# A change to a kernel

A Trainium2 kernel in raw Bass. Each change is traced through the code before it is run; then its result is given, and at the end why.

## The inputs

The reference program's inputs, by name, type and shape:

~~~text
x: float32 [64, 128, 128]
ctx_1024: float32 [64, 120, 128]
mask_1x1xSxS2_ik0: int32 [1, 1, 128, 120]
L0_attn_in_proj: float32 [128, 64]
L0_attn_out_proj: float32 [64, 128]
L0_attn_frequencies: float32 [64]
L0_attn_decays: float32 [64]
L0_attn_ss_W: float32 [128, 128]
L0_attn_ss_b: float32 [128]
L0_attn_gate_W: float32 [128, 128]
L0_attn_gate_b: float32 [128]
L0_attn_fin_W: float32 [128, 128]
L0_attn_fin_b: float32 [128]
L0_xattn_w_q: float32 [128, 128]
L0_xattn_b_q: float32 [128]
L0_xattn_w_k: float32 [128, 128]
L0_xattn_b_k: float32 [128]
L0_xattn_w_v: float32 [128, 128]
L0_xattn_b_v: float32 [128]
L0_xattn_w_o: float32 [128, 128]
L0_xattn_b_o: float32 [128]
L0_ffn_U1: float32 [128, 32]
L0_ffn_V1: float32 [32, 512]
L0_ffn_b1: float32 [512]
L0_ffn_U2: float32 [512, 32]
L0_ffn_V2: float32 [32, 128]
L0_ffn_b2: float32 [128]
L1_attn_W: float32 [128, 128]
L1_attn_b: float32 [128]
L1_xattn_Wq: float32 [128, 128]
L1_xattn_bq: float32 [128]
L1_xattn_Wk: float32 [128, 128]
L1_xattn_bk: float32 [128]
L1_xattn_Wv: float32 [128, 128]
L1_xattn_bv: float32 [128]
L1_xattn_Wo: float32 [128, 128]
L1_xattn_bo: float32 [128]
L1_xattn_gamma: float32 [128]
L1_xattn_beta: float32 [128]
L1_ffn_w_gate: float32 [352, 128]
L1_ffn_w_up: float32 [352, 128]
L1_ffn_w_down: float32 [128, 352]
~~~

## The kernel

This version passes the check below. Parts that the changes do not touch are left out, as marked.

~~~python
import math
from contextlib import ExitStack
import concourse.bass as bass
from concourse import mybir
ALU = mybir.AluOpType
ACT = mybir.ActivationFunctionType
AX = mybir.AxisListType
F32 = mybir.dt.float32
BF16 = mybir.dt.bfloat16
I32 = mybir.dt.int32
P = 128
B, L, D = 64, 128, 128
LC = 120
GB = 4
G = B // GB
W = GB * P
WC = GB * LC
NH, HD = 16, 8
# ... lines 19 to 22 left out
QB = 16
CH = 4
CG = 8
# ... lines 26 to 30 left out
    def runs(self, lag):
        return self.looped or 0 <= self.t - lag < self.total
    def item(self, lag):
        return self.t - lag
    def slot(self, lag, n=2):
        return (self.phase - lag) % n
    def reused(self, lag, n=2):
        return self.looped or self.t - lag >= n
def pipeline(eng, total, lags, step, unroll=2, depth=2):
    start = -(-(lags + depth) // unroll) * unroll
    for t in range(start):
        step(Step(t, t, total, False))
    with eng.Fori(start, total - unroll + 1, unroll) as i:
        for u in range(unroll):
            step(Step(i + u, u, total, True))
    for t in range(total, total + lags):
        step(Step(t, t, total, False))
def held(eng, sem, value):
    eng.wait_ge(sem, value)
    eng.sem_inc(PASSED[0], 1)
PASSED = []
class Norm:
    def __init__(self, c, name, lag, count=GB):
        self.lag = lag
        self.st = c.sb(name + "_st", [P, 2, GB, 6])
# ... lines 56 to 66 stand in the diff
        if s.reused(lag):
            dve.wait_ge(self.normed, GB * (g - 1))
        for b in range(GB):
            dve.bn_stats(self.st[:, k, b, :], x[:, b, :]).then_inc(self.stats_done, 1)
        held(dve, self.stats_done, GB * (g + 1))
        for b in range(GB):
            dve.bn_aggr(self.mv[:, k, b, :], self.st[:, k, b, :]).then_inc(self.moments_ready, 1)
    def rstd(self, pool, s, lag):
        g, k = s.item(lag), s.slot(lag)
        held(pool, self.moments_ready, GB * (g + 1))
        pool.tensor_scalar(self.ve[:, k, :], self.mv[:, k, :, 1], EPS, None,
                           ALU.add).then_inc(self.var_eps, 1)
# ... lines 79 to 84 stand in the diff
        for b in range(GB):
            dve.tensor_scalar(out[:, b, :], x[:, b, :], self.mv[:, k, b, 0:1], self.rs[:, k, b:b + 1],
                              ALU.subtract, ALU.mult).then_inc(self.normed, 1)
# ... lines 88 to 90 left out
    def sb(self, name, shape, dt=F32):
        return self.now.enter_context(self.nc.sbuf_tensor(name, shape, dt))
    def ps(self, name, shape, dt=F32):
        return self.now.enter_context(self.nc.psum_tensor(name, shape, dt))
    def sem(self, name):
        self.sems.append(self.now.enter_context(self.nc.semaphore(name)))
        return self.sems[-1]
# ... lines 98 to 107 left out
    part, outer, (step, n) = [list(x) for x in ap.ap]
    return bass.AP(ap.tensor, ap.offset + step * (n - 1), [part, outer, [-step, n]])
def setup(c, A):
# ... lines 111 to 131 left out
    with ExitStack() as st:
# ... lines 133 to 159 left out
        decayed, phase_ready, cosine, product_ready = (c.sem("decayed"), c.sem("phase_ready"),
                                                       c.sem("cosine"), c.sem("product_ready"))
        folded, folded_copied, kernel_made = c.sem("folded"), c.sem("folded_copied"), c.sem("kernel_made")
        masks_ready, masks_turned = c.sem("masks_ready"), c.sem("masks_turned")
        quantized, turned, turned_copied = c.sem("w_quantized"), c.sem("w_turned"), c.sem("w_turned_copied")
# ... lines 165 to 188 left out
        with nc.Block() as block:
# ... lines 190 to 201 left out
            def _(act):
# ... lines 203 to 210 left out
                act.activation(cs[:], r[3][:], ACT.Sin, bias=half_pi[:, 0:1], scale=-1.0).then_inc(cosine, 1)
# ... lines 212 to 216 left out
            def _(dve):
# ... lines 218 to 224 left out
                own(dve.tensor_tensor(wk[:], inT[:], outp[:], ALU.mult))
                dve.wait_ge(decayed, 1)
                dve.tensor_scalar(dl[:], iota[:], edec[:, 0:1], -1.0, ALU.mult, ALU.mult).then_inc(phase_ready, 1)
                own(dve.tensor_scalar(fr[:], freq[:], 2.0 * math.pi, None, ALU.mult))
                own(dve.tensor_scalar(ph[:], iota[:], fr[:, 0:1], None, ALU.mult))
# ... lines 230 to 233 left out
                own(dve.tensor_scalar(turn0[:], ph[:], 1 / (2 * math.pi), magic, ALU.mult, ALU.add))
                own(dve.tensor_scalar(turn[:], turn0[:], magic, None, ALU.subtract))
                own(dve.scalar_tensor_tensor(r[0][:], turn[:], -c1, ph[:], ALU.mult, ALU.add))
                own(dve.scalar_tensor_tensor(r[1][:], turn[:], -c2, r[0][:], ALU.mult, ALU.add))
                own(dve.scalar_tensor_tensor(r[2][:], turn[:], -c3, r[1][:], ALU.mult, ALU.add))
                dve.scalar_tensor_tensor(r[3][:], r[2][:], -1.0, r[2][:], ALU.mult, ALU.max).then_inc(phase_ready, 1)
                own(dve.tensor_scalar(seen[:], mask[:], 0.0, None, ALU.not_equal))
                own(dve.reduce_max(anyq[:], seen[:], AX.X))
                own(dve.tensor_scalar(hid[:], seen[:], 1.0, -NEG, ALU.subtract, ALU.mult))
                own(dve.tensor_scalar(c.pen[:], hid[:], anyq[:, 0:1], None, ALU.mult))
# ... lines 244 to 247 left out
                dve.tensor_tensor(states[:], mag[:], cs[:], ALU.mult).then_inc(product_ready, 1)
                for t, k, rows_k, width in quant:
                    nb = width // QB
                    blk = lambda ap: ap.rearrange("p (n k) -> p n k", k=QB)
                    x = t[0:rows_k, k, :]
                    for f in fp4_steps(dve, rows_k, nb, blk(x), blk(x), q_am, q_sc, q_rs, q_a, q_e, q_m):
# ... lines 254 to 260 left out
                for i, (src, rows_k, cols_k, dst) in enumerate(moves):
                    dve.wait_ge(turned, i + 1)
                    dve.tensor_copy(dst, pq[i % 2][0:cols_k, 0:rows_k]).then_inc(turned_copied, 1)
            @block.tensor
            def _(pe):
# ... lines 266 to 274 left out
                pe.wait_ge(product_ready, 1)
                pe.matmul(pk[:, 0:L], wk[:], states[:], start=True, stop=True).then_inc(kernel_made, 1)
                pe.wait_ge(quantized, len(quant))
                for i, (src, rows_k, cols_k, dst) in enumerate(moves):
                    if i >= 2:
                        pe.wait_ge(turned_copied, i - 1)
                    pe.transpose(pq[i % 2][0:cols_k, 0:rows_k], src, c.ident[0:rows_k, 0:rows_k]).then_inc(turned, 1)
# ... lines 282 to 285 left out
def fp4_steps(dve, p, nb, x, out, am, sc, rs, a, e, m):
    n = nb * QB
    v = lambda t: t[0:p, 0:n].rearrange("p (n k) -> p n k", k=QB)
    yield dve.tensor_reduce(am[0:p, 0:nb], x, AX.X, ALU.max, apply_absolute_value=True)
    yield dve.tensor_scalar(sc[0:p, 0:nb], am[0:p, 0:nb], 1.0 / 6.0, 1e-12, ALU.mult, ALU.max)
    yield dve.reciprocal(rs[0:p, 0:nb], sc[0:p, 0:nb])
    yield dve.tensor_tensor(v(a), x, spread(rs[0:p, 0:nb], QB), ALU.mult)
    yield dve.tensor_scalar(e[0:p, 0:n].bitcast(I32), a[0:p, 0:n].bitcast(I32), 0x7F800000, None, ALU.bitwise_and)
    yield dve.tensor_scalar(m[0:p, 0:n], e[0:p, 0:n], 1.0, MAGIC, ALU.max, ALU.mult)
    yield dve.scalar_tensor_tensor(e[0:p, 0:n], a[0:p, 0:n], BELOW, m[0:p, 0:n], ALU.mult, ALU.add)
    yield dve.tensor_tensor(a[0:p, 0:n], e[0:p, 0:n], m[0:p, 0:n], ALU.subtract)
    yield dve.tensor_tensor(out, v(a), spread(sc[0:p, 0:nb], QB), ALU.mult)
def phase_gate(c, A):
    nc = c.nc
    xin, xn = c.sb("b_xin", [P, 2, GB, D]), c.sb("b_xn", [P, 2, GB, D])
# ... lines 301 to 303 left out
    ln = Norm(c, "ln0", 0)
    x_loaded = [c.sem(f"b_x_loaded{i}") for i in range(2)]
    turned, xT_ready, gate_made, gate_ready = (c.sem("b_turned"), c.sem("b_xT_ready"),
                                               c.sem("b_gate_made"), c.sem("b_gate_ready"))
    kept, stored = c.sem("b_kept"), [c.sem(f"b_stored{i}") for i in range(2)]
    LAGS = 4
    with nc.Block() as block:
        @block.sync
        def _(sp):
            def step(s):
                if s.runs(0):
                    g, k = s.item(0), s.slot(0)
# ... lines 316 to 326 stand in the diff
        def _(dve):
            def step(s):
                if s.runs(0):
                    g, k = s.item(0), s.slot(0)
                    dve.wait_ge(x_loaded[k], 8 * (g - k) + 16)
                    ln.stats(dve, s, 0, xin[:, k])
                if s.runs(1):
                    g, k = s.item(1), s.slot(1)
                    if s.reused(1):
                        dve.wait_ge(turned, g - 1)
                        dve.wait_ge(kept, g - 1)
                    ln.apply(dve, s, 1, xn[:, k], xin[:, k])
            pipeline(dve, G, LAGS, step)
        @block.gpsimd
        def _(pool):
            def step(s):
                if s.runs(0):
                    ln.rstd(pool, s, 0)
                if s.runs(1):
                    g, k = s.item(1), s.slot(1)
                    held(pool, ln.normed, GB * (g + 1))
                    pool.tensor_copy(c.u_all[:, :, bass.ds(g * GB, GB)],
                                     xn[:, k].rearrange("p b d -> p d b")).then_inc(kept, 1)
            pipeline(pool, G, LAGS, step)
        @block.tensor
        def _(pe):
            def step(s):
                if s.runs(2):
                    g, k = s.item(2), s.slot(2)
                    pe.wait_ge(ln.normed, GB * (g + 1))
                    if s.reused(2):
                        pe.wait_ge(xT_ready, g - 1)
                    for b in range(GB):
                        last = pe.transpose(psT[k][:, b * P:(b + 1) * P], xn[:, k, b, :], c.ident[:])
                    last.then_inc(turned, 1)
# ... lines 362 to 369 left out
        def _(act):
            def step(s):
                if s.runs(2):
                    g, k = s.item(2), s.slot(2)
                    act.wait_ge(turned, g + 1)
# ... lines 375 to 377 left out
                if s.runs(3):
# ... lines 379 to 382 left out
                    act.activation(gT[:, k], psG[k][:], ACT.Gelu,
                                   bias=c.col["gate_b"][:, 0:1]).then_inc(gate_ready, 1)
            pipeline(act, G, LAGS, step)
def phase_conv(c, A):
    nc = c.nc
    STEPS = D // CG
# ... lines 389 to 396 left out
    LAGS = 1
    with nc.Block() as block:
        @block.sync
        def _(sp):
            def step(s):
                if s.runs(0):
                    g, k = s.item(0), s.slot(0)
                    if s.reused(0):
# ... lines 405 to 415 stand in the diff
        def _(pool):
            def step(s):
                if s.runs(0):
# ... lines 419 to 422 left out
            pipeline(pool, STEPS, LAGS, step)
        @block.tensor
        def _(pe):
# ... lines 426 to 438 left out
            pipeline(pe, STEPS, LAGS, step)
        @block.scalar
        def _(act):
# ... lines 442 to 450 left out
            pipeline(act, STEPS, LAGS, step)
def phase_mix(c, A):
# ... lines 453 to 465 left out
    LAGS = 4
    conv_v = A["conv_s"].rearrange("b h l -> h b l")
    with nc.Block() as block:
        @block.sync
        def _(sp):
            def step(s):
# ... lines 472 to 477 left out
                    sp.dma_start(gT[:, k], A["gate_s"][:, bass.ds(g * W, W)]).then_inc(loaded[k], 16)
                if s.runs(1):
                    g, k = s.item(1), s.slot(1)
# ... lines 481 to 491 stand in the diff
        def _(pool):
            add_bias(c, pool, LAGS, 2, xr, xb, c.row["fin_b"], x_loaded, x_ready, biased)
        @block.tensor
# ... lines 495 to 513 left out
        def _(act):
            def step(s):
                if s.runs(0):
# ... lines 517 to 520 left out
                    act.activation(sT[:, k], psS[k][:], ACT.Gelu,
                                   bias=c.col["ss_b"][:, 0:1]).then_inc(ss_ready, 1)
            pipeline(act, G, LAGS, step)
        @block.vector
        def _(dve):
            def step(s):
                if s.runs(1):
# ... lines 528 to 532 left out
                    dve.tensor_tensor(pT[:, k], sT[:, k], gT[:, k], ALU.mult).then_inc(gated, 1)
# ... lines 534 to 553 left out
def phase_scores(c, A):
    nc = c.nc
    xin, xn = c.sb("e_xin", [P, 2, GB, D]), c.sb("e_xn", [P, 2, GB, D])
# ... lines 557 to 567 left out
    ln = Norm(c, "ln1", 0)
# ... lines 569 to 576 left out
    turned, xT_ready = c.sem("e_turned"), c.sem("e_xT_ready")
# ... lines 578 to 580 left out
    LAGS = 4
    UNITS = 2 * GB
    with nc.Block() as block:
        @block.sync
        def _(sp):
            sp.wait_ge(cleared, 1)
            def step(s):
                if s.runs(0):
                    g, k = s.item(0), s.slot(0)
                    if s.reused(0):
                        held(sp, ln.normed, GB * (g - 1))
# ... lines 592 to 616 stand in the diff
        @block.gpsimd
        def _(pool):
            pool.memset(kbd[:], 0.0).then_inc(cleared, 1)
# ... lines 620 to 625 stand in the diff
                        held(pool, k_placed[k], NH * 8 * (g - k))
                    pool.tensor_copy(kb[:, k], kT[:, k]).then_inc(kb_ready, 1)
                if s.runs(1):
# ... lines 629 to 635 left out
        def _(pe):
            def step(s):
                if s.runs(1):
                    g, k = s.item(1), s.slot(1)
                    pe.wait_ge(ln.normed, GB * (g + 1))
                    if s.reused(1, 1):
                        pe.wait_ge(xT_ready, g)
                    for b in range(GB):
                        last = pe.transpose(psT[:, b * P:(b + 1) * P], xn[:, k, b, :], c.ident[:])
                    last.then_inc(turned, 1)
# ... lines 646 to 683 left out
        def _(act):
            def step(s):
                if s.runs(1):
                    g, k = s.item(1), s.slot(1)
                    act.wait_ge(turned, g + 1)
# ... lines 689 to 691 left out
                if s.runs(0):
# ... lines 693 to 697 left out
                    act.activation(kT[:, k], psK[:, 0:WC], ACT.Identity,
                                   bias=c.col["bk"][:, 0:1]).then_inc(kT_ready, 1)
                if s.runs(3):
                    g, k = s.item(3), s.slot(3)
                    act.wait_ge(n_turned, g + 1)
# ... lines 703 to 708 stand in the diff
            def step(s):
                if s.runs(0):
                    g, k = s.item(0), s.slot(0)
                    dve.wait_ge(x_loaded[k], 8 * (g - k) + 16)
                    ln.stats(dve, s, 0, xin[:, k])
                if s.runs(1):
# ... lines 715 to 719 left out
                    dve.scalar_tensor_tensor(
                        qT[:, k].rearrange("p (b q) -> p b q", b=GB), psQ[:].rearrange("p (b q) -> p b q", b=GB),
                        c.col["bq"][:, 0:1], c.any_row[:].unsqueeze(1).broadcast_to([P, GB, P]),
                        ALU.add, ALU.mult).then_inc(qT_ready, 1)
                if s.runs(2):
# ... lines 725 to 727 left out
                    for b in range(GB):
                        for half in range(2):
                            dve.wait_ge(scored, UNITS * g + 2 * b + half + 1)
# ... lines 731 to 741 stand in the diff
                    if s.reused(2):
                        dve.wait_ge(n_turned, g - 1)
                    dve.tensor_copy(nmb[:, k, :, 0, :], nm[:, k]).then_inc(upper, 1)
# ... lines 745 to 754 left out
    def runs(self, lag):
        return self.s.looped or 0 <= GB * self.s.t + self.b - lag < B
    def reused(self, lag, n=2):
        return self.s.looped or GB * self.s.t + self.b - lag >= n
def phase_attend(c, A):
# ... lines 760 to 764 left out
    shift = c.sb("f_shift", [LC + 2, 2, NH, P], BF16)
# ... lines 766 to 787 left out
    LAGS = 2
# ... lines 789 to 794 left out
    with nc.Block() as block:
        @block.sync
        def _(sp):
            sp.wait_ge(cleared, 1)
            def step(s):
                for b in range(GB):
                    t = BatchStep(s, b)
                    if t.runs(0):
# ... lines 803 to 815 left out
                        sp.dma_start(shift[LC:LC + 2, r % 2],
                                     A["n_s"][bass.ds(g * P + r * 2 * NH, 2 * NH), :].rearrange(
                                         "(t h) q -> t h q", t=2)).then_inc(n_placed[r % 2], 16)
                if s.runs(1):
                    g, k = s.item(1), s.slot(1)
# ... lines 821 to 831 stand in the diff
        def _(pool):
            pool.memset(qbd[:], 0.0).then_inc(cleared, 1)
            add_bias(c, pool, LAGS, 1, xr, xb, c.row["bo"], x_loaded, x_ready, biased)
        @block.tensor
        def _(pe):
            pe.wait_ge(prepared, 7)
            def step(s):
                for b in range(GB):
                    t = BatchStep(s, b)
                    if t.runs(0):
# ... lines 842 to 852 left out
                        for half in range(2):
                            if t.reused(0, 1):
                                pe.wait_ge(exped, 2 * j + half - 1)
                            for i in range(2):
# ... lines 857 to 860 left out
                                last = pe.matmul(out, sel[:], shift[:, m, h:h + 4, :], start=False, stop=True)
# ... lines 862 to 900 left out
        def _(act):
            def step(s):
                for b in range(GB):
                    t = BatchStep(s, b)
                    if t.runs(0):
# ... lines 906 to 908 left out
                        for half in range(2):
                            act.wait_ge(scored, 2 * j + half + 1)
                            act.activation(pr[:, m, 8 * half:8 * half + 8, :].rearrange("p h q -> p (h q)"),
                                           psS[half][:].rearrange("p i q -> p (i q)"), ACT.Exp,
                                           scale=float(HD) ** -0.5).then_inc(exped, 1)
# ... lines 914 to 927 left out
        def _(dve):
# ... lines 929 to 931 left out
            for k in range(2):
# ... lines 933 to 935 left out
                dve.tensor_copy(shift[0:LC, k], c.penT[:].unsqueeze(1).broadcast_to([LC, NH, P])).then_inc(prepared, 1)
            dve.tensor_copy(sel[0:LC, :], c.identb[0:LC, 0:LC]).then_inc(prepared, 1)
            def step(s):
                for b in range(GB):
# ... lines 940 to 950 left out
                    if t.runs(2):
# ... lines 952 to 958 left out
                        dve.tensor_tensor(on[:, m, :].rearrange("p (s j d) -> p s j d", j=2, d=HD),
                                          both[:, :, 0:16].rearrange("p s (j d) -> p s j d", j=2),
                                          rd[:, m].unsqueeze(3).broadcast_to([P, SL, 2, HD]),
                                          ALU.mult).then_inc(normalized, 1)
# ... lines 963 to 971 left out
def phase_ffn(c, A):
    nc = c.nc
    xin, xn = c.sb("g_xin", [P, 2, GB, D]), c.sb("g_xn", [P, 2, GB, D])
# ... lines 975 to 979 left out
    ln = Norm(c, "ln2", 0)
# ... lines 981 to 983 left out
    turned, xT_ready, h_made, h_ready = c.sem("g_turned"), c.sem("g_xT_ready"), c.sem("g_h_made"), c.sem("g_h_ready")
    out_made, biased, x_ready = c.sem("g_out_made"), c.sem("g_biased"), c.sem("g_x_ready")
    LAGS = 4
    with nc.Block() as block:
        @block.sync
        def _(sp):
            def step(s):
                if s.runs(0):
                    g, k = s.item(0), s.slot(0)
                    if s.reused(0):
                        held(sp, ln.normed, GB * (g - 1))
                    sp.dma_start(xin[:, k], A["x2"][:, bass.ds(g * GB, GB), :]).then_inc(in_loaded[k], 16)
                if s.runs(2):
                    g, k = s.item(2), s.slot(2)
# ... lines 998 to 1008 stand in the diff
        def _(pool):
            def step(s):
                if s.runs(0):
                    ln.rstd(pool, s, 0)
# ... lines 1013 to 1021 left out
        def _(pe):
            def step(s):
                if s.runs(1):
                    g, k = s.item(1), s.slot(1)
                    pe.wait_ge(ln.normed, GB * (g + 1))
                    if s.reused(1, 1):
                        pe.wait_ge(xT_ready, g)
                    for b in range(GB):
                        last = pe.transpose(psT[:, b * P:(b + 1) * P], xn[:, k, b, :], c.ident[:])
                    last.then_inc(turned, 1)
# ... lines 1032 to 1050 left out
        def _(act):
            def step(s):
                if s.runs(1):
                    g, k = s.item(1), s.slot(1)
                    act.wait_ge(turned, g + 1)
# ... lines 1056 to 1060 left out
                    for f in range(FC):
                        act.wait_ge(h_made, FC * g + f + 1)
                        act.activation(hT[:, k, f, :], psH[f][:], ACT.Gelu_apprx_tanh,
                                       bias=c.b1[:, f:f + 1]).then_inc(h_ready, 1)
            pipeline(act, G, LAGS, step)
        @block.vector
        def _(dve):
            def step(s):
                if s.runs(0):
                    g, k = s.item(0), s.slot(0)
                    dve.wait_ge(in_loaded[k], 8 * (g - k) + 16)
                    ln.stats(dve, s, 0, xin[:, k])
                if s.runs(3):
                    add_residual(dve, s, 3, xo, psO, xb, out_made, biased, stored, x_ready)
                if s.runs(0):
                    g, k = s.item(0), s.slot(0)
                    if s.reused(0):
                        dve.wait_ge(turned, g - 1)
                    ln.apply(dve, s, 0, xn[:, k], xin[:, k])
            pipeline(dve, G, LAGS, step)
def phase_self(c, A):
    nc = c.nc
    xin, xn = c.sb("h_xin", [P, 2, GB, D]), c.sb("h_xn", [P, 2, GB, D])
# ... lines 1084 to 1093 left out
    ln = Norm(c, "ln3", 0)
# ... lines 1095 to 1097 left out
    turned, xT_ready, fT_made, fT_ready = (c.sem("h_turned"), c.sem("h_xT_ready"), c.sem("h_fT_made"),
# ... lines 1099 to 1104 left out
    LAGS = 6
    with nc.Block() as block:
        @block.sync
        def _(sp):
            def step(s):
                if s.runs(0):
                    g, k = s.item(0), s.slot(0)
# ... lines 1112 to 1127 stand in the diff
        def _(pool):
# ... lines 1129 to 1134 stand in the diff
            def step(s):
                if s.runs(1):
                    g, k = s.item(1), s.slot(1)
                    pe.wait_ge(ln.normed, GB * (g + 1))
                    if s.reused(1, 1):
                        pe.wait_ge(xT_ready, g)
                    for b in range(GB):
                        last = pe.transpose(psT[:, b * P:(b + 1) * P], xn[:, k, b, :], c.ident[:])
                    last.then_inc(turned, 1)
# ... lines 1144 to 1182 left out
        def _(act):
            def step(s):
                if s.runs(1):
                    g, k = s.item(1), s.slot(1)
                    act.wait_ge(turned, g + 1)
# ... lines 1188 to 1190 left out
                if s.runs(2):
# ... lines 1192 to 1195 left out
                    act.activation(fT[:, k], psF[:], ACT.Identity, bias=c.ab_col[:, 0:1]).then_inc(fT_ready, 1)
                if s.runs(3):
# ... lines 1198 to 1202 left out
                    for b in range(GB):
                        act.activation(ex[:, k, b, :], es[:, k, b, :], ACT.Exp, bias=nmx[:, k, b:b + 1],
                                       accum_out=den[:, k, b:b + 1]).then_inc(exped, 1)
                if s.runs(4):
                    g, k = s.item(4), s.slot(4)
                    act.wait_ge(e_turned, g + 1)
# ... lines 1209 to 1214 stand in the diff
            def step(s):
                if s.runs(0):
                    g, k = s.item(0), s.slot(0)
                    dve.wait_ge(in_loaded[k], 8 * (g - k) + 16)
                    ln.stats(dve, s, 0, xin[:, k])
# ... lines 1220 to 1226 left out
                if s.runs(5):
# ... lines 1228 to 1233 left out
                    for b in range(GB):
                        dve.scalar_tensor_tensor(xo[:, k, b, :], psA[k][:, b, :], rden[:, k, b:b + 1], xr[:, k, b, :],
                                                 ALU.mult, ALU.add).then_inc(x_ready, 1)
# ... lines 1237 to 1245 left out
                if s.runs(4):
                    g, k = s.item(4), s.slot(4)
                    dve.wait_ge(exped, GB * (g + 1))
# ... lines 1249 to 1259 stand in the diff
    xin, xn = c.sb("i_xin", [P, 2, GB, D]), c.sb("i_xn", [P, 2, GB, D])
    cin = c.sb("i_cin", [P, 2, WC])
    kz, ke, kr, kn = (c.sb("i_" + n, [LC, 2, GB, D]) for n in ("kz", "ke", "kr", "kn"))
# ... lines 1263 to 1273 left out
    ln, ln2 = Norm(c, "ln4", 0), Norm(c, "ln4b", 0)
# ... lines 1275 to 1281 left out
    turned, xT_ready, q_made, qe_ready, qr_ready, qT_ready = (
# ... lines 1283 to 1287 left out
    ab_ready, out_made, y_ready, zg_ready, xb_ready, x_ready = (
        c.sem("i_ab_ready"), c.sem("i_out_made"), c.sem("i_y_ready"), c.sem("i_zg_ready"), c.sem("i_xb_ready"),
        c.sem("i_x_ready"))
    LAGS = 6
    bc = lambda t: t[:].unsqueeze(1).broadcast_to([P, GB, D])
    bck = lambda t: t[0:LC, :].unsqueeze(1).broadcast_to([LC, GB, D])
    with nc.Block() as block:
        @block.sync
        def _(sp):
            def step(s):
                if s.runs(0):
                    g, k = s.item(0), s.slot(0)
                    if s.reused(0):
                        held(sp, ln.normed, GB * (g - 1))
# ... lines 1302 to 1317 stand in the diff
        def _(pool):
# ... lines 1319 to 1324 stand in the diff
                        held(pool, kn_ready, g - 1)
                    pool.tensor_scalar(kr[:, k], kz[:, k], 0.0, None, ALU.max).then_inc(kr_ready, 1)
# ... lines 1327 to 1332 stand in the diff
                    pool.tensor_tensor(xb[:, k], xr[:, k], bc(c.row["beta"]), ALU.add).then_inc(xb_ready, 1)
                    pool.wait_ge(ln2.normed, GB * (g + 1))
                    pool.tensor_tensor(zg[:, k], z[:, k], bc(c.row["gamma"]), ALU.mult).then_inc(zg_ready, 1)
                if s.runs(1):
                    g, k = s.item(1), s.slot(1)
                    pool.wait_ge(ln.normed, GB * (g + 1))
                    if s.reused(1, 4):
                        pool.wait_ge(y_ready, g - 3)
                    pool.tensor_tensor(ab[:, s.slot(1, 4)], xn[:, k], bc(c.row["xbo"]), ALU.add).then_inc(ab_ready, 1)
            pipeline(pool, G, LAGS, step, unroll=4)
        @block.tensor
        def _(pe):
            pe.wait_ge(ones_set, 1)
            def step(s):
# ... lines 1347 to 1355 left out
                if s.runs(1):
                    g, k = s.item(1), s.slot(1)
                    pe.wait_ge(ln.normed, GB * (g + 1))
                    if s.reused(1, 1):
                        pe.wait_ge(xT_ready, g)
                    for b in range(GB):
                        last = pe.transpose(psT[:, b * P:(b + 1) * P], xn[:, k, b, :], c.ident[:])
                    last.then_inc(turned, 1)
# ... lines 1364 to 1397 left out
        def _(act):
            def step(s):
# ... lines 1400 to 1406 left out
                if s.runs(1):
                    g, k = s.item(1), s.slot(1)
                    act.wait_ge(turned, g + 1)
# ... lines 1410 to 1412 left out
                if s.runs(2):
# ... lines 1414 to 1419 left out
                             psV[:, :, 0:2 * (D + 2)]).then_inc(sum_ready, 1)
                    act.wait_ge(q_made, g + 1)
                    if s.reused(2):
# ... lines 1423 to 1428 stand in the diff
            dve.memset(vz[:, :, :, D:D + 2], 1.0).then_inc(ones_set, 1)
            def step(s):
                if s.runs(0):
# ... lines 1432 to 1440 left out
                    ln.stats(dve, s, 0, xin[:, k])
                if s.runs(4):
                    g, k = s.item(4), s.slot(4)
                    dve.wait_ge(out_made, g + 1)
                    dve.wait_ge(ab_ready, g + 1)
                    if s.reused(4):
                        dve.wait_ge(ln2.normed, GB * (g - 1))
                    dve.tensor_tensor(y[:, k], psO[:], ab[:, s.slot(4, 4)], ALU.add).then_inc(y_ready, 1)
                if s.runs(5):
                    g, k = s.item(5), s.slot(5)
                    dve.wait_ge(y_ready, g + 1)
                    ln2.stats(dve, s, 5, y[:, k])
# ... lines 1453 to 1459 left out
                if s.runs(3):
# ... lines 1461 to 1470 left out
                    for b in range(GB):
                        cols = slice(b * P, (b + 1) * P)
                        dve.tensor_scalar(dn[:, k, cols], qT[:, k, cols], kv[:, k, b, D:D + 1], 1e-6,
                                          ALU.mult, ALU.add).then_inc(dn_ready, 1)
# ... lines 1475 to 1477 left out
                    dve.reciprocal(rdn[:, k], dn[:, k]).then_inc(rdn_ready, 1)
                    dve.wait_ge(rdn_ready, g + 1)
                    dve.wait_ge(num_made, g + 1)
# ... lines 1481 to 1497 stand in the diff
                    dve.wait_ge(xb_ready, g + 1)
                    if s.reused(6):
                        dve.wait_ge(stored[k], 8 * (g - k))
                    dve.tensor_tensor(xo[:, k], zg[:, k], xb[:, k], ALU.add).then_inc(x_ready, 1)
            pipeline(dve, G, LAGS, step, unroll=4)
class Quant:
    def __init__(self, c, name, nb):
        self.nb, n = nb, nb * QB
        self.n = n
        self.am, self.rs = c.sb(name + "_am", [P, nb]), c.sb(name + "_rs", [P, nb])
        self.sc = c.sb(name + "_sc", [P, 2, nb])
        self.a, self.m, self.e = c.sb(name + "_a", [P, n]), c.sb(name + "_m", [P, n]), c.sb(name + "_e", [P, n])
        self.r, self.v = c.sb(name + "_r", [P, n]), c.sb(name + "_v", [P, n])
        self.peak, self.scale, self.inverse = (c.sem(name + "_peak"), c.sem(name + "_scale"),
# ... lines 1512 to 1515 left out
    def scales(self, dve, s, lag, x):
        g, k = s.item(lag), s.slot(lag)
        if s.reused(lag, 1):
            dve.wait_ge(self.scale, g)
# ... lines 1520 to 1524 left out
        dve.tensor_scalar(self.sc[:, k], self.am[:], 1.0 / 6.0, 1e-12, ALU.mult, ALU.max).then_inc(self.scale, 1)
        dve.wait_ge(self.scale, g + 1)
        dve.reciprocal(self.rs[:], self.sc[:, k]).then_inc(self.inverse, 1)
    def scaling(self, pool, s, lag, x):
# ... lines 1529 to 1532 left out
        pool.tensor_tensor(self.a[:].rearrange("p (n k) -> p n k", k=QB), x, spread(self.rs[:], QB),
                           ALU.mult).then_inc(self.scaled, 1)
    def rounding(self, dve, s, lag):
# ... lines 1536 to 1544 left out
        dve.tensor_scalar(self.m[:], self.e[:], 1.0, MAGIC, ALU.max, ALU.mult).then_inc(self.magic, 1)
        dve.wait_ge(self.magic, g + 1)
        dve.scalar_tensor_tensor(self.r[:], self.a[:], BELOW, self.m[:], ALU.mult, ALU.add).then_inc(self.added, 1)
# ... lines 1548 to 1551 left out
    def unscaling(self, pool, s, lag, out):
        g, k = s.item(lag), s.slot(lag)
        pool.wait_ge(self.rounded, g + 1)
        pool.tensor_tensor(out, self.v[:].rearrange("p (n k) -> p n k", k=QB), spread(self.sc[:, k], QB),
                           ALU.mult).then_inc(self.ready, 1)
def phase_quant(c, A):
    nc = c.nc
    xin, xn, xq = (c.sb("j_" + n, [P, 2, GB, D]) for n in ("xin", "xn", "xq"))
# ... lines 1560 to 1569 left out
    ln = Norm(c, "ln5", 0)
# ... lines 1571 to 1574 left out
    turned, xT_ready, gate_made, up_made, silu_ready, h_ready = (
# ... lines 1576 to 1579 left out
    LAGS = 6
    KC = (P, P, IN - 2 * P)
    with nc.Block() as block:
        @block.sync
        def _(sp):
            def step(s):
                if s.runs(0):
                    g, k = s.item(0), s.slot(0)
                    if s.reused(0):
                        held(sp, ln.normed, GB * (g - 1))
                    sp.dma_start(xin[:, k], A["x5"][:, bass.ds(g * GB, GB), :]).then_inc(in_loaded[k], 16)
                if s.runs(4):
                    g, k = s.item(4), s.slot(4)
# ... lines 1593 to 1603 stand in the diff
        def _(pool):
            def step(s):
                if s.runs(0):
                    ln.rstd(pool, s, 0)
# ... lines 1608 to 1612 left out
                if s.runs(1):
                    g, k = s.item(1), s.slot(1)
                    qx.scaling(pool, s, 1, xn[:, k].rearrange("p b (n k) -> p (b n) k", k=QB))
# ... lines 1616 to 1618 left out
                if s.runs(1):
                    g, k = s.item(1), s.slot(1)
                    if s.reused(1):
                        pool.wait_ge(turned, g - 1)
# ... lines 1623 to 1625 left out
        def _(pe):
            def step(s):
                if s.runs(2):
# ... lines 1629 to 1634 left out
                    last.then_inc(turned, 1)
# ... lines 1636 to 1667 left out
        def _(act):
            def step(s):
                if s.runs(2):
                    g, k = s.item(2), s.slot(2)
                    act.wait_ge(turned, g + 1)
# ... lines 1673 to 1692 left out
        def _(dve):
            def step(s):
                if s.runs(0):
                    g, k = s.item(0), s.slot(0)
                    dve.wait_ge(in_loaded[k], 8 * (g - k) + 16)
                    ln.stats(dve, s, 0, xin[:, k])
# ... lines 1699 to 1704 left out
                if s.runs(2):
# ... lines 1706 to 1708 left out
                    for b in range(GB):
                        dve.wait_ge(silu_ready, GB * g + b + 1)
                        dve.wait_ge(up_made, GB * g + b + 1)
                        dve.tensor_tensor(hn[:, k, b, :], psU[b % 2][:, 0:IN], gs[:, b % 2, :], ALU.mult).then_inc(h_ready, 1)
# ... lines 1713 to 1721 left out
                if s.runs(0):
# ... lines 1723 to 1725 left out
                    ln.apply(dve, s, 0, xn[:, k], xin[:, k])
                    dve.wait_ge(ln.normed, GB * (g + 1))
                    qx.scales(dve, s, 0, xn[:, k].rearrange("p b (n k) -> p (b n) k", k=QB))
# ... lines 1729 to 1787 left out
~~~

## The check

Each version is built for the chip and then run in the instruction-level simulator with its race detector on. The run must end, and the outputs must be finite and agree with the reference within bounds. A version can fail by a data race, a semaphore race, a deadlock, NaN or inf, wrong values, a read of memory that it has not written, or a refusal by the build. The simulator fills memory that was never written with NaN and refuses most reads of bytes that still belong to an earlier tile. The race detector takes semaphore waits and drains, with what follows from them, as order. Queue order serves between TensorE's matmuls and transposes, except in the row-tile case below; on another engine it does not order a compute instruction's write after an earlier compute instruction's read, whatever the distance. It also counts as data races, when nothing orders them, two engines on one PSUM bank and 32-partition quadrant, reads included; two matmuls from different row tiles of one tiling mode into one bank and quadrant; and two Pool instructions in which different Q7 cores both read or both write the same 16 partitions, the cores being counted from each operand's start partition. A wait on an engine's compute instruction covers its earlier compute instructions. Most reads of SBUF or PSUM bytes last written under another tensor's name are refused, padding included.

## Change 1, to the kernel above

~~~diff
--- before.py
+++ after.py
@@ -56,11 +56,15 @@
         self.mv = c.sb(name + "_mv", [P, 2, GB, 2])
         self.ve = c.sb(name + "_ve", [P, 2, GB])
         self.rs = c.sb(name + "_rs", [P, 2, GB])
+        self.ms = c.sb(name + "_ms", [P, 2, GB])
+        self.nb = c.sb(name + "_nb", [P, 2, GB])
         self.half = c.neg_half
         self.stats_done = c.sem(name + "_stats_done")
         self.moments_ready = c.sem(name + "_moments_ready")
         self.var_eps = c.sem(name + "_var_eps")
         self.rstd_ready = c.sem(name + "_rstd_ready")
+        self.product_ready = c.sem(name + "_product_ready")
+        self.shift_ready = c.sem(name + "_shift_ready")
         self.normed = c.sem(name + "_normed")
     def stats(self, dve, s, lag, x):
         g, k = s.item(lag), s.slot(lag)
@@ -79,6 +83,20 @@
         pool.wait_ge(self.var_eps, g + 1)
         pool.tensor_tensor(self.rs[:, k, :], self.ve[:, k, :], self.half[:, 0:GB],
                            ALU.pow).then_inc(self.rstd_ready, 1)
+    def shift(self, pool, s, lag):
+        g, k = s.item(lag), s.slot(lag)
+        pool.wait_ge(self.rstd_ready, g + 1)
+        pool.tensor_tensor(self.ms[:, k, :], self.mv[:, k, :, 0], self.rs[:, k, :],
+                           ALU.mult).then_inc(self.product_ready, 1)
+        held(pool, self.product_ready, g + 1)
+        pool.tensor_scalar(self.nb[:, k, :], self.ms[:, k, :], -1.0, None,
+                           ALU.mult).then_inc(self.shift_ready, 1)
+    def apply_act(self, act, s, lag, out, x):
+        g, k = s.item(lag), s.slot(lag)
+        act.wait_ge(self.shift_ready, g + 1)
+        for b in range(GB):
+            act.activation(out[:, b, :], x[:, b, :], ACT.Identity, bias=self.nb[:, k, b:b + 1],
+                           scale=self.rs[:, k, b:b + 1]).then_inc(self.normed, 1)
     def apply(self, dve, s, lag, out, x):
         g, k = s.item(lag), s.slot(lag)
         dve.wait_ge(self.rstd_ready, g + 1)
@@ -316,11 +334,11 @@
                     if s.reused(0):
                         held(sp, ln.normed, GB * (g - 1))
                     sp.dma_start(xin[:, k], A["x"][:, bass.ds(g * GB, GB), :]).then_inc(x_loaded[k], 16)
-                if s.runs(4):
-                    g, k = s.item(4), s.slot(4)
+                if s.runs(5):
+                    g, k = s.item(5), s.slot(5)
                     held(sp, gate_ready, g + 1)
                     sp.dma_start(A["gate_s"][:, bass.ds(g * W, W)], gT[:, k]).then_inc(stored[k], 16)
-            pipeline(sp, G, LAGS, step)
+            pipeline(sp, G, LAGS + 1, step)
             for k in range(2):
                 sp.wait_ge(stored[k], 16 * (G // 2))
         @block.vector
@@ -405,11 +423,11 @@
                         held(sp, conv_made, 2 * (g - 1))
                     src = bass.AP(kpad.tensor, g * (CG * 2 * L), [[1, P], [2 * L, CG], [1, L]])
                     sp.dma_start(toe[:, k], src).then_inc(toe_loaded[k], 16)
-                if s.runs(1):
-                    g, k = s.item(1), s.slot(1)
+                if s.runs(2):
+                    g, k = s.item(2), s.slot(2)
                     held(sp, conv_copied, 2 * (g + 1))
                     sp.dma_start(A["conv_s"][:, bass.ds(g * CG, CG), :], cv[:, k]).then_inc(stored[k], 16)
-            pipeline(sp, STEPS, LAGS, step)
+            pipeline(sp, STEPS, LAGS + 1, step)
             for k in range(2):
                 sp.wait_ge(stored[k], 16 * (STEPS // 2))
         @block.gpsimd
@@ -481,11 +499,11 @@
                     if s.reused(1):
                         held(sp, biased, g - 1)
                     sp.dma_start(xr[:, k], A["x"][:, bass.ds(g * GB, GB), :]).then_inc(x_loaded[k], 16)
-                if s.runs(4):
-                    g, k = s.item(4), s.slot(4)
+                if s.runs(5):
+                    g, k = s.item(5), s.slot(5)
                     held(sp, x_ready, g + 1)
                     sp.dma_start(A["x1"][:, bass.ds(g * GB, GB), :], xo[:, k]).then_inc(stored[k], 16)
-            pipeline(sp, G, LAGS, step)
+            pipeline(sp, G, LAGS + 1, step)
             for k in range(2):
                 sp.wait_ge(stored[k], 16 * (G // 2))
         @block.gpsimd
@@ -592,25 +610,25 @@
                         held(sp, k_made, g - 1)
                     sp.dma_start(xin[:, k], A["x1"][:, bass.ds(g * GB, GB), :]).then_inc(x_loaded[k], 16)
                     sp.dma_start(cin[:, k], A["ctxT"][:, bass.ds(g * WC, WC)]).then_inc(c_loaded[k], 16)
-                if s.runs(1):
-                    g, k = s.item(1), s.slot(1)
+                if s.runs(2):
+                    g, k = s.item(2), s.slot(2)
                     held(sp, kT_ready, g + 1)
                     sp.dma_start(A["k_s"][:, bass.ds(g * WC, WC)], kT[:, k]).then_inc(k_stored[k], 16)
                     held(sp, kb_ready, g + 1)
-                    if s.reused(1):
+                    if s.reused(2):
                         held(sp, scored, UNITS * (g - 1))
                     for h in range(NH):
                         sp.dma_start(kbd[h * HD:(h + 1) * HD, k, h, :],
                                      kb[h * HD:(h + 1) * HD, k, :]).then_inc(k_placed[k], 16)
-                if s.runs(2):
-                    g, k = s.item(2), s.slot(2)
+                if s.runs(3):
+                    g, k = s.item(3), s.slot(3)
                     held(sp, qT_ready, g + 1)
                     sp.dma_start(A["q_s"][:, bass.ds(g * W, W)], qT[:, k]).then_inc(q_stored[k], 16)
-                if s.runs(4):
-                    g, k = s.item(4), s.slot(4)
+                if s.runs(5):
+                    g, k = s.item(5), s.slot(5)
                     held(sp, nT_ready, g + 1)
                     sp.dma_start(A["n_s"][bass.ds(g * P, P), :], nT[:, k]).then_inc(n_stored[k], 16)
-            pipeline(sp, G, LAGS, step)
+            pipeline(sp, G, LAGS + 1, step)
             for k in range(2):
                 for done in (k_stored[k], q_stored[k], n_stored[k]):
                     sp.wait_ge(done, 16 * (G // 2))
@@ -620,6 +638,7 @@
             def step(s):
                 if s.runs(0):
                     ln.rstd(pool, s, 0)
+                    ln.shift(pool, s, 0)
                     g, k = s.item(0), s.slot(0)
                     pool.wait_ge(kT_ready, g + 1)
                     if s.reused(0):
@@ -703,6 +722,11 @@
                     if s.reused(3):
                         act.wait_ge(n_stored[k], 8 * (g - k))
                     act.copy(nT[:, k], psN[:, 0:P]).then_inc(nT_ready, 1)
+                if s.runs(0):
+                    g, k = s.item(0), s.slot(0)
+                    if s.reused(0):
+                        act.wait_ge(turned, g - 1)
+                    ln.apply_act(act, s, 0, xn[:, k], xin[:, k])
             pipeline(act, G, LAGS, step)
         @block.vector
         def _(dve):
@@ -731,11 +755,6 @@
                             dve.tensor_reduce(nm[:, k, b, 8 * half:8 * half + 8].rearrange("p (i h) -> p i h", i=2),
                                               psS[half][:, :, 0:4 * LC].rearrange("p i (h k) -> p i h k", h=4),
                                               AX.X, ALU.max, negate=True).then_inc(maxed, 1)
-                if s.runs(0):
-                    g, k = s.item(0), s.slot(0)
-                    if s.reused(0):
-                        dve.wait_ge(turned, g - 1)
-                    ln.apply(dve, s, 0, xn[:, k], xin[:, k])
                 if s.runs(2):
                     g, k = s.item(2), s.slot(2)
                     dve.wait_ge(maxed, UNITS * (g + 1))
@@ -821,11 +840,11 @@
                     if s.reused(1):
                         held(sp, biased, g - 1)
                     sp.dma_start(xr[:, k], A["x1"][:, bass.ds(g * GB, GB), :]).then_inc(x_loaded[k], 16)
-                if s.runs(2):
-                    g, k = s.item(2), s.slot(2)
+                if s.runs(3):
+                    g, k = s.item(3), s.slot(3)
                     held(sp, x_ready, g + 1)
                     sp.dma_start(A["x2"][:, bass.ds(g * GB, GB), :], xo[:, k]).then_inc(stored[k], 16)
-            pipeline(sp, G, LAGS, step)
+            pipeline(sp, G, LAGS + 1, step)
             for k in range(2):
                 sp.wait_ge(stored[k], 16 * (G // 2))
         @block.gpsimd
@@ -998,11 +1017,11 @@
                     if s.reused(2):
                         held(sp, biased, g - 1)
                     sp.dma_start(xr[:, k], A["x2"][:, bass.ds(g * GB, GB), :]).then_inc(x_loaded[k], 16)
-                if s.runs(4):
-                    g, k = s.item(4), s.slot(4)
+                if s.runs(5):
+                    g, k = s.item(5), s.slot(5)
                     held(sp, x_ready, g + 1)
                     sp.dma_start(A["x3"][:, bass.ds(g * GB, GB), :], xo[:, k]).then_inc(stored[k], 16)
-            pipeline(sp, G, LAGS, step)
+            pipeline(sp, G, LAGS + 1, step)
             for k in range(2):
                 sp.wait_ge(stored[k], 16 * (G // 2))
         @block.gpsimd
@@ -1112,16 +1131,16 @@
                     if s.reused(0):
                         held(sp, ln.normed, GB * (g - 1))
                     sp.dma_start(xin[:, k], A["x3"][:, bass.ds(g * GB, GB), :]).then_inc(in_loaded[k], 16)
-                if s.runs(3):
-                    g, k = s.item(3), s.slot(3)
-                    if s.reused(3):
+                if s.runs(4):
+                    g, k = s.item(4), s.slot(4)
+                    if s.reused(4):
                         held(sp, x_ready, GB * (g - 1))
                     sp.dma_start(xr[:, k], A["x3"][:, bass.ds(g * GB, GB), :]).then_inc(x_loaded[k], 16)
-                if s.runs(6):
-                    g, k = s.item(6), s.slot(6)
+                if s.runs(7):
+                    g, k = s.item(7), s.slot(7)
                     held(sp, x_ready, GB * (g + 1))
                     sp.dma_start(A["x4"][:, bass.ds(g * GB, GB), :], xo[:, k]).then_inc(stored[k], 16)
-            pipeline(sp, G, LAGS, step)
+            pipeline(sp, G, LAGS + 1, step)
             for k in range(2):
                 sp.wait_ge(stored[k], 16 * (G // 2))
         @block.gpsimd
@@ -1129,6 +1148,7 @@
             def step(s):
                 if s.runs(0):
                     ln.rstd(pool, s, 0)
+                    ln.shift(pool, s, 0)
             pipeline(pool, G, LAGS, step)
         @block.tensor
         def _(pe):
@@ -1209,6 +1229,11 @@
                     if s.reused(4):
                         act.wait_ge(out_made, g - 1)
                     act.copy(eT[:, k].rearrange("p b q -> p (b q)"), psP[:].rearrange("p b q -> p (b q)")).then_inc(eT_ready, 1)
+                if s.runs(0):
+                    g, k = s.item(0), s.slot(0)
+                    if s.reused(0):
+                        act.wait_ge(turned, g - 1)
+                    ln.apply_act(act, s, 0, xn[:, k], xin[:, k])
             pipeline(act, G, LAGS, step, unroll=4)
         @block.vector
         def _(dve):
@@ -1249,11 +1274,6 @@
                     if s.reused(4):
                         dve.wait_ge(x_ready, GB * (g - 1))
                     dve.reciprocal(rden[:, k], den[:, k]).then_inc(inverted, 1)
-                if s.runs(0):
-                    g, k = s.item(0), s.slot(0)
-                    if s.reused(0):
-                        dve.wait_ge(turned, g - 1)
-                    ln.apply(dve, s, 0, xn[:, k], xin[:, k])
             pipeline(dve, G, LAGS, step, unroll=4)
 def phase_linear(c, A):
     nc = c.nc
@@ -1302,16 +1322,16 @@
                         held(sp, kv_made, g - 1)
                     sp.dma_start(xin[:, k], A["x4"][:, bass.ds(g * GB, GB), :]).then_inc(pair[k], 16)
                     sp.dma_start(cin[:, k], A["ctxT"][:, bass.ds(g * WC, WC)]).then_inc(pair[k], 16)
-                if s.runs(3):
-                    g, k = s.item(3), s.slot(3)
-                    if s.reused(3):
+                if s.runs(4):
+                    g, k = s.item(4), s.slot(4)
+                    if s.reused(4):
                         held(sp, xb_ready, g - 1)
                     sp.dma_start(xr[:, k], A["x4"][:, bass.ds(g * GB, GB), :]).then_inc(x_loaded[k], 16)
-                if s.runs(6):
-                    g, k = s.item(6), s.slot(6)
+                if s.runs(7):
+                    g, k = s.item(7), s.slot(7)
                     held(sp, x_ready, g + 1)
                     sp.dma_start(A["x5"][:, bass.ds(g * GB, GB), :], xo[:, k]).then_inc(stored[k], 16)
-            pipeline(sp, G, LAGS, step)
+            pipeline(sp, G, LAGS + 1, step)
             for k in range(2):
                 sp.wait_ge(stored[k], 16 * (G // 2))
         @block.gpsimd
@@ -1319,6 +1339,7 @@
             def step(s):
                 if s.runs(0):
                     ln.rstd(pool, s, 0)
+                    ln.shift(pool, s, 0)
                     g, k = s.item(0), s.slot(0)
                     pool.wait_ge(kz_ready, g + 1)
                     if s.reused(0):
@@ -1327,6 +1348,7 @@
                 if s.runs(5):
                     g, k = s.item(5), s.slot(5)
                     ln2.rstd(pool, s, 5)
+                    ln2.shift(pool, s, 5)
                     pool.wait_ge(x_loaded[k], 8 * (g - k) + 16)
                     if s.reused(5):
                         pool.wait_ge(x_ready, g - 1)
@@ -1423,6 +1445,17 @@
                         act.wait_ge(qT_ready, g - 1)
                     act.activation(qe[:, k], psQ[:], ACT.Exp, bias=c.col["xbq"][:, 0:1]).then_inc(qe_ready, 1)
                     act.activation(qr[:, k], psQ[:], ACT.Relu, bias=c.col["xbq"][:, 0:1]).then_inc(qr_ready, 1)
+                if s.runs(0):
+                    g, k = s.item(0), s.slot(0)
+                    if s.reused(0):
+                        act.wait_ge(turned, g - 1)
+                        act.wait_ge(ab_ready, g - 1)
+                    ln.apply_act(act, s, 0, xn[:, k], xin[:, k])
+                if s.runs(5):
+                    g, k = s.item(5), s.slot(5)
+                    if s.reused(5):
+                        act.wait_ge(zg_ready, g - 1)
+                    ln2.apply_act(act, s, 5, z[:, k], y[:, k])
             pipeline(act, G, LAGS, step)
         @block.vector
         def _(dve):
@@ -1481,17 +1514,6 @@
                     if s.reused(3):
                         dve.wait_ge(out_made, g - 1)
                     dve.tensor_tensor(aT[:, k], psN[:], rdn[:, k], ALU.mult).then_inc(aT_ready, 1)
-                if s.runs(5):
-                    g, k = s.item(5), s.slot(5)
-                    if s.reused(5):
-                        dve.wait_ge(zg_ready, g - 1)
-                    ln2.apply(dve, s, 5, z[:, k], y[:, k])
-                if s.runs(0):
-                    g, k = s.item(0), s.slot(0)
-                    if s.reused(0):
-                        dve.wait_ge(turned, g - 1)
-                        dve.wait_ge(ab_ready, g - 1)
-                    ln.apply(dve, s, 0, xn[:, k], xin[:, k])
                 if s.runs(6):
                     g, k = s.item(6), s.slot(6)
                     dve.wait_ge(zg_ready, g + 1)
@@ -1593,11 +1615,11 @@
                     if s.reused(4):
                         held(sp, x_ready, g - 1)
                     sp.dma_start(xr[:, k], A["x5"][:, bass.ds(g * GB, GB), :]).then_inc(x_loaded[k], 16)
-                if s.runs(6):
-                    g, k = s.item(6), s.slot(6)
+                if s.runs(7):
+                    g, k = s.item(7), s.slot(7)
                     held(sp, x_ready, g + 1)
                     sp.dma_start(A["out"][:, bass.ds(g * GB, GB), :], xo[:, k]).then_inc(stored[k], 16)
-            pipeline(sp, G, LAGS, step)
+            pipeline(sp, G, LAGS + 1, step)
             for k in range(2):
                 sp.wait_ge(stored[k], 16 * (G // 2))
         @block.gpsimd
~~~

### Trace

1. Hunks in order.
- Norm init: `ms`, `nb` [P,2,GB] and two semaphores, `product_ready` and `shift_ready`.
- New methods: `shift` on Pool; `apply_act` on ScalarE, incrementing `normed`.
- Gate: store lag 4 to 5, SP depth LAGS+1.
- Conv: store lag 1 to 2.
- Mix: store lag 4 to 5.
- Scores SP: k lag 1 to 2, q 2 to 3, n 4 to 5. Scores Pool gains `shift`, ScalarE gains the apply, VectorE loses it.
- Attend: store 2 to 3. Ffn: store 4 to 5.
- Self: xr load 3 to 4, store 6 to 7; the apply moves to ScalarE.
- Linear: xr load 3 to 4, store 6 to 7; both applies move.
- Quant: store 6 to 7.

2. Arithmetic and operands. `apply_act` forms x*rs + nb, with ms = mean*rs and nb = -ms, so the result is (x-mean)*rs. `bias=self.nb[:, k, b:b + 1]` and `scale=self.rs[:, k, b:b + 1]` are [128,1] fp32 SBUF pointers. The Trainium skill's page "ScalarE: Activation LUTs" gives func(scale*in+bias) with either as a per-partition pointer, as one fused multiply-add. The Pool operands are all SBUF and start at partition 0, so each Q7 core stays on its own 16 partitions. The operands are legal, and the rounding difference is fp32 small.

3. New RAW chain, g=0. VectorE waits for the xin load, runs `bn_stats`, is held on stats_done 4, and `bn_aggr` raises moments_ready to 4. Pool is held on 4, writes `ve`, waits var_eps 1, writes `rs` and raises rstd_ready to 1. `shift` waits rstd_ready 1, writes `ms`, is held on product_ready 1, writes `nb`, and shift_ready is 1. ScalarE waits shift_ready 1. Is `rs` covered, although ScalarE never waits on rstd_ready? Pool waited on rstd_ready before it wrote `ms`, so it is. The load of xin is covered through stats. `nb` slot 0 is written before its first read.

4. Slot reuse, g=2, k=0. `dve.wait_ge(self.normed, GB * (g - 1))` is 4: the four activations of g=0 are complete. Could `bn_stats` overwrite `st` while the old `bn_aggr` reads it, now that `normed` belongs to another engine? normed 4 follows shift_ready 1, which follows moments_ready 4, so the old aggregate is done. `mv`: its mean was read by Pool before shift_ready and no longer by the apply. `rs`, `ms`, `nb`: Pool writes them after moments_ready 12, which follows normed 4, which follows the old reads of all three. At g=9 the value is 32, groups 0 to 7, so g-2=7 is included. At g=15 it is 56, groups 0 to 13. All close.

5. xn in scores and self. ScalarE writes xn[k] after `act.wait_ge(turned, g - 1)`, i.e. the transposes of g-2. PE reads after `pe.wait_ge(ln.normed, GB * (g + 1))`. SP reloads xin after normed GB*(g-1), which now covers ScalarE's read and, through the chain, VectorE's stats read. Closed.

6. Linear, two norms. xn is also read by Pool for `ab`; `act.wait_ge(ab_ready, g - 1)` moved along with the block. y: VectorE writes y(g) after ln2.normed GB*(g-1), so ScalarE has read y(g-2). z: ScalarE writes after zg_ready g-1, Pool's read of z(g-2). Pool waits ln2.normed before `zg`. y RAW reaches ScalarE through VectorE's `y_ready` wait, stats and Pool. Closed.

7. Deadlock in scores, middle step t=9. ScalarE before its apply: turned(8), kT(9), n_turned(6); then turned of group 7 and shift_ready 10. PE's transpose of group 8 needs the apply of 8, done at ScalarE's step 8. Pool's shift(9) needs moments(9), from VectorE at the start of step 9, which needs normed(7). Pool's step 8 needs kT_ready 9, given earlier in ScalarE's step 8. Nothing printed that ScalarE awaits at step 9 needs apply(9).

8. Does the later SP store stall it? At step 9 SP loads x(9) after normed(7) and k_made for group 7, then stores kT(7) and places kb(7), then q(6), then n(4). Pool at group 9 needs k_placed of group 7: value NH*8*(9-1)=1024, four placements of 256 into slot 1 (groups 1, 3, 5, 7), all issued by SP step 9. Their predecessors kb_ready 8 and scored UNITS*6 (groups 0 to 5) are earlier work. Scoring of group 7 occurs at step 9 too, and the placement does not wait for it. VectorE writes qT(8) and needs the store of group 6: SP step 9. nT(6) needs the store of 4: SP step 9. No return edge from those SP waits to ScalarE's, Pool's or VectorE's step 9 is printed. kbd's overwrite of g-2 is guarded by scored UNITS*(g-1).

9. Self, t=9. SP loads xr(5) after x_ready 16, groups 0 to 3. VectorE at lag 5 uses xr(4), loaded at SP step 8, and xo(4) needs the store of 2 = lag 7 at step 9. SP reaches it after normed(7) and x_ready of group 3, finished in VectorE's step 8. ScalarE's apply(9) needs Pool's shift(9) and turned 8, and stats stand first in VectorE's step. No cycle.

10. Linear, t=9. Pool: rstd(9), shift(9), the kr part, then ln2.rstd(4), ln2.shift(4), xb(4), and a wait on ln2.normed(4). ScalarE: apply(9), then ln2 apply(4). Apply(9) needs ab_ready 8, made in Pool's step 8, not in its runs(1) of step 9. Pool's step 8 needs ln2.normed(3), at the end of ScalarE's step 8. VectorE's runs(4), y(5), needs ln2.normed of group 3, also step 8; runs(6) needs zg(3), Pool step 8. xr(4) comes at SP step 8; xr(5) needs xb(3), Pool step 8. The order advances.

11. The remaining stores. Gate: gT(t-3) and the store of t-5 meet at SP step t; SP's load there waits normed(t-2), VectorE's step t-1. Ffn: xo(t-3) and the store of t-5 likewise. Conv: SP's load waits conv_made 2*(g-1), then stores group g-2. Mix, attend and quant wait on x_ready of older items; their xo writers are left out in part. Drain: LAGS+1 adds one tail trip, so stored[k] reaches 16*8=128, the final wait.

12. Slot parity. `pipeline` start for SP: LAGS 4 to 5 gives ceil(7/2)*2=8; 6 to 7 gives 10; conv 2 gives 4; attend 3 gives 6. All are even, so phase parity holds, and 16 minus each is even, so the loops end at 15. The first looped item at lag 7 is 3, so `reused` as true is right (x_ready and stored counts positive). ScalarE with lag 5 starts at 8: item 3, slot 1. Right.

13. Lost cover. A wait on `normed` used to imply that VectorE's earlier instructions of that step were complete: the psS reductions in scores, the `den` reciprocal in self, psN reads in linear. It no longer does. Guards for psS should be `maxed`, for den `inverted`, for psN `aT_ready`; those semaphores are incremented in the printed lines, but PE 646-683 and 1364-1397 and ScalarE 1198-1202, where they would be waited on, are left out. No printed line shows a race, so this stays a residual risk.

14. Semaphores. Each `normed` has one incrementing engine: ScalarE for ln1, ln3, ln4, ln4b, VectorE for the others. No phase calls both applies on one Norm. Growth is 64 bytes per partition per Norm and two semaphores; the totals cannot be formed from the printed lines.

15. Weighing. No fault follows from printed lines. The riskiest new access is the overwrite of `mv` and `nb` against Pool's and ScalarE's reads, closed by `dve.wait_ge(self.normed, GB * (g - 1))` and the moments chain. What remains is step 13's hidden cover. The forecast is a pass.

Verdict before the run: it passes the check (chance of passing: 77 in 100).

### Result

The version passed the check.

## Why change 1 passed

A near version deadlocked:

~~~text
DeadlockException: Deadlock detected!
simulate(): machine quiescent with 9 timeline(s) still parked — deadlock:
  Core 0: SP waits for DVE, DVE waits for SP.
  The program has branches, so an instruction said to be still to come may never run.
  Core 0: SP is stuck at I-6658 (EventSemaphore, just before kernel.py:1138): h_x_ready (Sem106) is 8 and must be >= 12. DVE I-7781 (TensorScalarPtr, kernel.py:1260) would add 1, but DVE is stuck at it; 39 more instructions would add to it.
[cut]
~~~

From that version to this one:

~~~diff
--- before.py
+++ after.py
@@ -1132,7 +1132,7 @@
                         held(sp, ln.normed, GB * (g - 1))
                     sp.dma_start(xin[:, k], A["x3"][:, bass.ds(g * GB, GB), :]).then_inc(in_loaded[k], 16)
-                if s.runs(3):
-                    g, k = s.item(3), s.slot(3)
-                    if s.reused(3):
+                if s.runs(4):
+                    g, k = s.item(4), s.slot(4)
+                    if s.reused(4):
                         held(sp, x_ready, GB * (g - 1))
                     sp.dma_start(xr[:, k], A["x3"][:, bass.ds(g * GB, GB), :]).then_inc(x_loaded[k], 16)
@@ -1323,7 +1323,7 @@
                     sp.dma_start(xin[:, k], A["x4"][:, bass.ds(g * GB, GB), :]).then_inc(pair[k], 16)
                     sp.dma_start(cin[:, k], A["ctxT"][:, bass.ds(g * WC, WC)]).then_inc(pair[k], 16)
-                if s.runs(3):
-                    g, k = s.item(3), s.slot(3)
-                    if s.reused(3):
+                if s.runs(4):
+                    g, k = s.item(4), s.slot(4)
+                    if s.reused(4):
                         held(sp, xb_ready, g - 1)
                     sp.dma_start(xr[:, k], A["x4"][:, bass.ds(g * GB, GB), :]).then_inc(x_loaded[k], 16)
~~~

The place most likely to break is `phase_self`, where the store moves to lag 7 and `xo` has two slots.

At SP step t, `held(sp, x_ready, GB * (g - 1))` stands before the store. With the load at lag 4, g = t-4, so SP needs x_ready for items up to t-6. VectorE finishes those at lag 5 in step t-1, and they need only the store of t-8, issued in SP step t-1. At t = 7, g = 3 and the value is 8.

The near version keeps the load at lag 3. At t = 7, g = 4 and the wait is for 12, as the message says, with `h_x_ready` at 8. Items 0 and 1 are done. Item 2 reuses slot 0 of `xo` and needs the store of item 0, which at lag 7 stands behind SP's own wait in step 7. VectorE's stop at I-7781 is likely this stored wait; its line is left out, but the message says SP and DVE wait for each other.

The rule comes from the code's in-order streams and two slots: a wait ahead of a store must not need an item whose slot that store frees. The message confirms the cycle. The old lag 3 was safe beside a store at lag 6, since item 0's store stood in step 6. The message does not show that the linear load needed its shift; that alone was not run.

On a chip. No chip run of this version is shown, and a pass in the simulator leaves that open.

The trace in hindsight. The forecast was right. Step 9 decided it: `xr(5)` at t = 9 waits for x_ready 16, groups 0 to 3, which VectorE ends in its step 8, while the store of 2 comes in SP step 9. That rules out the very cycle the near version fell into, though step 15 ranked `mv` and `nb` as the riskiest access instead.

Step 9's need for the store of 2, and the store wait for `qT` in step 8, rested on left-out lines; the one for `nT` is printed, `act.wait_ge(n_stored[k], 8 * (g - k))`. Step 13 left the cover of `psS`, `den` and `psN` open for the same reason; the run with the race detector settles that doubt in the simulator. Step 14 could not form the space total, and the build accepted it.

To carry over. When a store on an in-order queue is delayed by a step, recheck every wait issued before it in the same step: none may need an item whose output slot that store frees, so a load gated on that output may have to move by a step too.
